# A change to a kernel

A Trainium2 kernel in raw Bass. Each change is traced through the code before it is run; then its result is given, and at the end why.

## The inputs

The reference program's inputs, by name, type and shape:

~~~text
x: float32 [8, 256, 1024]
ctx_4096: float32 [8, 256, 1024]
L0_xattn_Wq: float32 [1024, 1024]
L0_xattn_bq: float32 [1024]
L0_xattn_Wk: float32 [1024, 1024]
L0_xattn_bk: float32 [1024]
L0_ffn_qweight: int32 [128, 1024]
L0_ffn_qzeros: int32 [8, 128]
L0_ffn_scales: float32 [8, 1024]
L0_ffn_bias: float32 [1024]
L0_ffn_g_idx: int32 [1024]
~~~

## The kernel

This version passes the check below. Parts that the changes do not touch are left out, as marked.

~~~python
from contextlib import ExitStack
import concourse.bass as bass
from concourse import mybir
ALU = mybir.AluOpType
ACT = mybir.ActivationFunctionType
AX_X = mybir.AxisListType.X
F32 = mybir.dt.float32
F32R = mybir.dt.float32r
BF16 = mybir.dt.bfloat16
I32 = mybir.dt.int32
P = 128
HALF = 512
EPS = 1e-5
NIB = 4
MASK = (1 << NIB) - 1
QUADRANTS = (0, 32, 64)
def wait(eng, sem, events):
    if not (isinstance(events, int) and events <= 0):
        eng.wait_ge(sem, events)
class Count:
    def __init__(self, sem, start=0):
        self.sem, self.start = sem, start
    def wait(self, eng, events):
        if isinstance(events, int) and events <= 0:
            return
        eng.wait_ge(self.sem, events + self.start)
class Order:
    def __init__(self, eng, sem):
        self.eng, self.sem, self.base, self.k = eng, sem, 0, 0
    def link(self, ins):
        ins.then_inc(self.sem, 1)
        self.k += 1
        self.eng.wait_ge(self.sem, self.base + self.k)
# ... lines 34 to 36 left out
    def enter(self, turn, per_turn):
        self.start, self.per_turn = self.base + self.k, per_turn
        self.base, self.k = self.start + turn * per_turn, 0
    def leave(self, turns):
        assert self.k == self.per_turn, (self.k, self.per_turn)
        self.base, self.k = self.start + turns * self.per_turn, 0
def xattn_ffn_kernel(nc, x, ctx, Wq, bq, Wk, bk, qweight, qzeros, scales, bias, g_idx, out):
    B, S, D = x.shape
    G = scales.shape[0]
    assert ctx.shape == x.shape and S == 2 * P and D == 2 * HALF and bq.shape[0] == D
    NB = D // P
    QT = S // P
    PACK = 32 // NIB
# ... lines 50 to 52 left out
    x_rows = x.rearrange("b (t p) d -> b p t d", p=P)
    ctx_rows = ctx.rearrange("b (t p) d -> b p t d", p=P)
# ... lines 55 to 57 left out
    x1_dram = nc.dram_tensor("x1_scratch", [B * QT, P, D], F32).ap()
    x1_batches = x1_dram.rearrange("(b t) p d -> b p t d", t=QT)
    with ExitStack() as stack:
        def sb(name, shape, dt):
            return stack.enter_context(nc.sbuf_tensor(name, shape, dt))
        def sem(name):
            return stack.enter_context(nc.semaphore(name))
        started = []
        def count(name, start):
            started.append(Count(sem(name), start))
            return started[-1]
        proj_hi = sb("proj_hi", [P, NB, D], F32R)
        proj_lo = sb("proj_lo", [P, NB, D], F32R)
# ... lines 71 to 79 stand in the diff
        tT_hi, tT_lo = part(2, NB), part(3, NB)
        cT_hi, cT_lo = part(4, NB), part(5, NB)
        cn_hi, cn_lo = part(6, QT), part(7, QT)
        yT_hi = [shared[:, (2 * i) * D:(2 * i + 1) * D] for i in range(2)]
        yT_lo = [shared[:, (2 * i + 1) * D:(2 * i + 2) * D] for i in range(2)]
        wf = sb("wf", [P, NB, D], F32)
        xin = sb("xin", [P, QT, D], F32)
        cin = sb("cin", [P, QT, D], F32)
        xres = sb("xres", [P, QT, D], F32)
        prob = sb("prob", [P, QT, S], F32)
        wq_pt = sb("wq_pt", [P, 2 * D], F32R)
        wq_hi = wq_pt[:, 0:D].rearrange("p (c i) -> p c i", c=NB)
        wq_lo = wq_pt[:, D:2 * D].rearrange("p (c i) -> p c i", c=NB)
        pT_hi = wq_pt[:, 0:QT * S].rearrange("p (k q) -> p k q", k=QT)
# ... lines 94 to 100 stand in the diff
        gid = sb("gid", [KT, D], BF16)
        s3 = sb("s3", [KT, D], BF16)
        zz = sb("zz", [KT, D], BF16)
        onehot = sb("onehot", [KT, P], BF16)
# ... lines 105 to 129 stand in the diff
        s_const = sem("constants_made")
        s_wkl = [sem(f"wk_loaded{i}") for i in range(4)]
        s_wkhi, s_wklo = sem("wk_hi"), sem("wk_lo")
        s_wql = [sem(f"wq_loaded{i}") for i in range(2)]
        s_wqhi, s_wqlo, s_wqused = sem("wq_hi"), sem("wq_lo"), sem("wq_used")
        s_m, s_mhi, s_mlo = sem("proj_summed"), sem("proj_hi_done"), count("proj_lo_done", 6)
        s_wcol, s_urow, s_ucol = sem("wcol_done"), sem("urow_copied"), sem("ucol_summed")
        s_bhl, s_tbl, s_oh = sem("bias_parts"), sem("tables_made"), sem("onehot_made")
        s_g, s_w = sem("gathered"), count("weights_half_made", 1)
        s_u, s_wr, s_wrow, s_cons = sem("u_summed"), sem("wrow_summed"), sem("wrow_copied"), sem("u_beta_done")
        s_x0, s_xl, s_stat, s_rstd, s_xn = sem("first_x_loaded"), sem("x_loaded"), sem("ln_stats"), sem("ln_rstd"), sem("xn_done")
        s_xtr, s_xhi, s_xlo = sem("xn_transposed"), sem("xT_hi_done"), sem("xT_lo_done")
        s_cl, s_ctr, s_chi, s_clo = sem("ctx_loaded"), sem("ctx_transposed"), sem("cT_hi_done"), sem("cT_lo_done")
        s_t, s_thi, s_tlo = sem("t_step"), sem("tT_hi_done"), sem("tT_lo_done")
        s_sc, s_eb, s_e = sem("scored"), sem("exp_bias"), sem("exp_done")
        s_ptr, s_phi, s_plo = sem("prob_transposed"), sem("pT_hi_done"), sem("pT_lo_done")
        s_cnhi, s_cnlo = sem("cn_hi_done"), sem("cn_lo_done")
        s_pv, s_x1, s_xrl, s_x1st = count("pv_summed", 1), count("x1_done", 1), sem("xres_loaded"), count("x1_stored", 1)
        s_dot = sem("row_terms")
# ... lines 149 to 151 left out
        s_ystat, s_yrstd, s_yn, s_yb = sem("y_stats"), sem("y_rstd"), sem("yn_done"), sem("x1_plus_bias")
# ... lines 153 to 155 left out
        s_dve, s_act, s_pool = sem("vector_order"), sem("scalar_order"), sem("gpsimd_order")
        s_pass = sem("wait_passed")
        wk_stage = [cin[:, 0, :], cin[:, 1, :], xin[:, 0, :], xin[:, 1, :]]
        wq_stage = [xres[:, i, :].rearrange("p (c i) -> p c i", c=NB) for i in range(2)]
        y_slot = [xin[:, 0, :], xin[:, 1, :], cin[:, 0, :], cin[:, 1, :]]
        yn_slot = [wrow[:, :], xres[:, 0, :]]
# ... lines 162 to 168 stand in the diff
        qz = wf[0:G, 2, 0:P].bitcast(I32)
        qz_n = wf[0:G, 6, :].bitcast(I32)
        LOOP_M = NB // 2 - 1
        UNROLL = 4
# ... lines 173 to 184 stand in the diff
                sp.sem_inc(c.sem, c.start)
            def load_wq(b, slot):
                sp.dma_start(wq_stage[slot], wq_rows[:, :, bass.ds(b * P, P)]).then_inc(s_wql[slot], 16)
            load_wq(0, 0)
            for c in range(NB):
                if c == 0:
                    for r, row in enumerate((bq, bk)):
                        sp.dma_start(bcols[:, r, :], row.rearrange("(p c) -> p c", c=NB)).then_inc(s_small, 16)
# ... lines 193 to 199 stand in the diff
                             ).then_inc(s_tab[0], 16)
                sp.dma_start(sc_f[q:q + G, :], scales).then_inc(s_tab[1], 16)
            sp.dma_start(qz, qzeros).then_inc(s_tab[2], 16)
            sp.dma_start(packed, qweight).then_inc(s_tab[2], 16)
            sp.dma_start(x_first, x_rows[0]).then_inc(s_x0, 16)
            sp.wait_ge(s_wklo, NB)
            sp.dma_start(xin[:, :, :], x_rows[1]).then_inc(s_xl, 16)
            sp.dma_start(cin[:, :, :], ctx_rows[0]).then_inc(s_cl, 16)
            def wq_turn(b, slot):
                sp.wait_ge(s_wqlo, 2 * b + 2)
                load_wq(b + 2, slot)
# ... lines 211 to 244 stand in the diff
            s_x1st.wait(sp, 16 * (B - 1))
            sp.dma_start(xres[:, :, :], x_rows[B - 1]).then_inc(s_xrl, 16)
            s_x1.wait(sp, 4 * B)
            sp.dma_start(x1_batches[B - 1], xres[:, :, :]).then_inc(s_x1st.sem, 16)
            s_x1st.wait(sp, 16 * B)
            sp.dma_start(bias_rows, bias.rearrange("(o n) -> o n", o=1).broadcast_to([P, D])).then_inc(s_bias, 16)
            def tile(k, j, ahead):
                if ahead:
# ... lines 253 to 265 left out
        def _(pool):
            order = Order(pool, s_pool)
            order.link(pool.memset(ident[:, :], 0.0))
            pool.affine_select(out=ident[:, :], in_=ident[:, :], compare_op=ALU.not_equal, fill=1.0,
                               base=0, pattern=[[-1, P]], channel_multiplier=1).then_inc(s_const, 1)
            pool.memset(power[:, :], -0.5).then_inc(s_const, 1)
            pool.memset(bhl_wide[:, 2 * NB:].bitcast(F32), 0.0).then_inc(s_const, 1)
            pool.memset(ones2[:, :], 1.0).then_inc(s_const, 1)
            pool.memset(gid_i, 0).then_inc(s_const, 1)
            pool.memset(sc_f, 0.0).then_inc(s_const, 1)
            pool.memset(zz[:, :], 0.0).then_inc(s_const, 1)
            order.link(pool.memset(pidi[:, :], 0))
            for q in QUADRANTS:
                order.link(pool.iota(pidi[q:q + G, :], [[0, 1]], base=0, channel_multiplier=1))
            pool.sem_inc(s_const, 1)
            def rsqrt(n, stat, var, done, made):
                pool.wait_ge(stat, n)
                pool.tensor_tensor(made, var, power[:, 0:made.shape[1]], ALU.pow).then_inc(done, 1)
            pool.wait_ge(s_tab[1], 16 * len(QUADRANTS))
            order.link(pool.tensor_tensor(sc_f, sc_f, sc_f, ALU.add))
            order.link(pool.tensor_copy(s3[:, :], sc_f))
            for lo, hi in ((32, 64), (64, KT), (64, KT)):
                order.link(pool.tensor_tensor(sc_f[lo:hi, :], sc_f[lo:hi, :], s3[lo:hi, :], ALU.subtract))
                order.link(pool.tensor_copy(s3[lo:hi, :], sc_f[lo:hi, :]))
            pool.sem_inc(s_tbl, 1)
# ... lines 291 to 312 stand in the diff
                                   ALU.subtract).then_inc(s_wlo[1], 1)
            def add_bias(t, j):
                pool.wait_ge(s_yn, t + 1)
                pool.tensor_tensor(y_slot[j], y_slot[j], bias_rows, ALU.add).then_inc(s_yb, 1)
            tile_rsqrt(1)
            pool.wait_ge(s_bias, 16)
            def tile(k, j, ahead=True):
                add_bias(UNROLL * k + j, j)
                if ahead:
                    tile_rsqrt(UNROLL * k + j + 2)
            with pool.Fori(0, LOOP_F) as k:
# ... lines 324 to 328 left out
        def _(act):
# ... lines 330 to 339 left out
            for c in range(NB):
                if c == 1:
                    wq_split(0, 0, 16, 1, first=True)
                if c == 0:
                    act.wait_ge(s_small, 32)
                    copy(bhl[:, :, 0], bcols[:, 0, :]).then_inc(s_bhl, 1)
                    for i in range(2):
                        copy(wk_hi[:, :, D + i], bcols[:, 1, :]).then_inc(s_bhl, 1)
                act.wait_ge(s_wkl[c % 4], 16 * (c // 4 + 1))
                copy(wk_hi[:, c, 0:D], wk_stage[c % 4]).then_inc(s_wkhi, 1)
            def proj(k, par, last=False):
# ... lines 351 to 354 left out
                for n in range(3):
                    act.wait_ge(s_m, 3 * b + n + 1)
                    cols = slice(n * SEG, min((n + 1) * SEG, D))
                    copy(proj_hi[:, b, cols], bank[3 * par + n][:, 0:cols.stop - cols.start]).then_inc(s_mhi, 1)
            with act.Fori(0, LOOP_M) as k:
# ... lines 360 to 362 left out
            proj(LOOP_M, 1, last=True)
            def x_hi(b, u):
                act.wait_ge(s_xtr, NU * b + u + 1)
                wait(act, s_t, NB * (b - 1) + 2 * u + 2)
                copy(flat(xT_hi[:, blocks(u), :]), bank[5][:, :]).then_inc(s_xhi, 1)
            def c_hi(b, u):
                act.wait_ge(s_ctr, NU * b + u + 1)
# ... lines 370 to 375 stand in the diff
            def first_after(i):
                if i < 3:
                    x_hi(0, i + 1)
                if i == 0:
                    for h in range(2):
                        act.wait_ge(s_wr, h + 1)
                        copy(wrow[:, h * HALF:(h + 1) * HALF], bank[4 + 3 * h][:, :]).then_inc(s_wrow, 1)
            def p_hi(b):
                act.wait_ge(s_ptr, b + 1)
                s_pv.wait(act, 4 * b)
                copy(pT_hi.rearrange("p k q -> p (k q)"), bank[4][:, :]).then_inc(s_phi, 1)
            def exps(b):
                act.wait_ge(s_eb, b + 1)
                wait(act, s_ptr, b)
                s_x1.wait(act, 4 * b)
                for q in range(QT):
                    act.activation(prob[:, q, :], bank[4][:, q * S:(q + 1) * S], ACT.Exp, bias=ebias[:, q:q + 1],
                                   scale=SCALE, accum_out=esum[:, q:q + 1]).then_inc(s_e, 1)
# ... lines 394 to 407 stand in the diff
                act.wait_ge(s_t, NB * b + NB)
                if first:
                    act.wait_ge(s_cons, 2)
# ... lines 411 to 419 stand in the diff
                act.wait_ge(s_cl, 16 * (b + 1))
# ... lines 421 to 431 stand in the diff
                    s_ff.wait(act, 2 * (t - 1))
                    copy(yT_hi[par][:, h * HALF:(h + 1) * HALF], y_bank[par][h][:, :]).then_inc(s_yhi, 1)
            w_hi(0)
            y_hi(0, 0)
            p_hi(B - 1)
            for t in range(1, NB // 2):
                w_hi(t)
            with act.Fori(0, LOOP_F) as k:
# ... lines 440 to 444 left out
        def _(dve):
            order = Order(dve, s_dve)
# ... lines 447 to 452 left out
            def wk_split(c):
                dve.wait_ge(s_wkhi, c + 1)
                low(wk_lo[:, c, 0:D], wk_stage[c % 4], wk_hi[:, c, 0:D], s_wklo)
            wq_split(0, 0, 0)
            for c in range(NB):
                if c == 1:
                    wq_split(0, 0, 1)
                if c == 0:
                    dve.wait_ge(s_bhl, 3)
                    low(bhl[:, :, 1], bcols[:, 0, :], bhl[:, :, 0], s_bhl)
# ... lines 463 to 482 stand in the diff
                dve.tensor_scalar(onehot[:, :], gid_t[:, t, :], pid[:, 0:1], None, ALU.is_equal).then_inc(s_oh, 1)
                if isinstance(t, int) and t == 0:
                    dve.wait_ge(s_xtr, NU)
                order.link(dve.tensor_single_scalar(wf[:, t, :].bitcast(I32), packed, MASK, ALU.bitwise_and))
                if not isinstance(t, int) or t < NB - 1:
                    order.link(dve.tensor_single_scalar(packed, packed, NIB, ALU.logical_shift_right))
            def weights(t, h):
                cols = slice(h * HALF, (h + 1) * HALF)
                dve.wait_ge(s_g, 2 * t + h + 1)
                order.link(dve.scalar_tensor_tensor(out=wf[:, t, cols], in0=wf[:, t, cols].bitcast(I32), scalar=0.0,
                                                    in1=bank[4][:, :], op0=ALU.not_equal, op1=ALU.subtract))
                dve.tensor_tensor(wf[:, t, cols], wf[:, t, cols], bank[7][:, :], ALU.mult).then_inc(s_w.sem, 1)
            def proj(k, par, last=False):
# ... lines 496 to 499 left out
                for n in range(3):
                    dve.wait_ge(s_mhi, 3 * b + n + 1)
                    cols = slice(n * SEG, min((n + 1) * SEG, D))
                    width = cols.stop - cols.start
                    if n == 2:
                        dve.tensor_copy(wcol[:, bass.ds(b, 1)], bank[3 * par + n][:, width:width + 1]).then_inc(s_wcol, 1)
                    low(proj_lo[:, b, cols], bank[3 * par + n][:, 0:width], proj_hi[:, b, cols], s_mlo.sem)
# ... lines 507 to 509 left out
            def x_of(b):
                return x_first if isinstance(b, int) and b == 0 else xin[:, :, :]
            def ln_stats(b):
                if isinstance(b, int) and b == 0:
                    dve.wait_ge(s_x0, 16)
                else:
                    dve.wait_ge(s_xl, 16 * b)
                src = x_of(b)
                for t in range(QT):
                    for h in range(2):
                        ins = dve.bn_stats(stats[:, t, h, :], src[:, t, h * HALF:(h + 1) * HALF])
                order.link_apart(ins, s_pass)
                for t in range(QT):
                    ins = dve.bn_aggr(mv[:, t, :], stats[:, t, :, :].rearrange("p h s -> p (h s)"))
                order.link(ins)
                dve.tensor_scalar(mv[:, :, 1], mv[:, :, 1], EPS, None, ALU.add).then_inc(s_stat, 1)
            def ln_apply(b):
                dve.wait_ge(s_rstd, b + 1)
                for t in range(QT):
                    dve.tensor_scalar(x_of(b)[:, t, :], x_of(b)[:, t, :], mv[:, t, 0:1], rstd[:, t:t + 1],
                                      ALU.subtract, ALU.mult).then_inc(s_xn, 1)
            ln_stats(0)
            ln_apply(0)
# ... lines 533 to 538 stand in the diff
                low(flat(xT_lo[:, blocks(u), :]), bank[5][:, :], flat(xT_hi[:, blocks(u), :]), s_xlo)
            def c_lo(b, u):
                dve.wait_ge(s_chi, NU * b + u + 1)
                low(flat(cT_lo[:, blocks(u), :]), bank[6][:, :], flat(cT_hi[:, blocks(u), :]), s_clo)
            def p_lo(b):
                dve.wait_ge(s_phi, b + 1)
                low(pT_lo.rearrange("p k q -> p (k q)"), bank[4][:, :], pT_hi.rearrange("p k q -> p (k q)"), s_plo)
# ... lines 546 to 554 stand in the diff
                    x_lo(0, i + 1)
                if i == 1:
                    dve.wait_ge(s_ucol, 1)
                    dve.tensor_copy(ucol[:, :], bank[6][:, 0:2 * NB].rearrange("p (j two) -> p j two", two=2)[:, :, 0]
                                    ).then_inc(s_cons, 1)
                    dve.tensor_copy(bsum[:, 1:2], bank[6][:, 2 * NB:2 * NB + 1]).then_inc(s_cons, 1)
                    dve.wait_ge(s_cons, 3)
                    dve.wait_ge(s_wrow, 2)
                    row_terms(0)
            def softmax_bias(b):
# ... lines 565 to 568 left out
                dve.scalar_tensor_tensor(out=ebias[:, :], in0=ccur[:, :], scalar=SCALE, in1=nmax[:, :],
                                         op0=ALU.mult, op1=ALU.add).then_inc(s_eb, 1)
            def residual(b, g, last=False):
                if g == 0:
                    dve.wait_ge(s_e, QT * (b + 1))
                    order.link(dve.reciprocal(rsum[:, :], esum[:, :]))
                    dve.wait_ge(s_xrl, 16 * (b + 1))
                q, cols = g // 2, slice(g % 2 * HALF, (g % 2 + 1) * HALF)
                s_pv.wait(dve, 4 * b + g + 1)
                dve.scalar_tensor_tensor(out=xres[:, q, cols], in0=pv_bank(g, last)[:, :], scalar=rsum[:, q:q + 1],
                                         in1=xres[:, q, cols], op0=ALU.mult, op1=ALU.add).then_inc(s_x1.sem, 1)
            def y_stats(t, j, turn):
                dve.wait_ge(s_yl[j], 16 * (turn + 1))
                for h in range(2):
                    ins = dve.bn_stats(stats[:, 0, h, :], y_slot[j][:, h * HALF:(h + 1) * HALF])
                order.link_apart(ins, s_pass)
                order.link(dve.bn_aggr(mv[:, 0, :], stats[:, 0, :, :].rearrange("p h s -> p (h s)")))
                dve.tensor_scalar(mv[:, 0, 1:2], mv[:, 0, 1:2], EPS, None, ALU.add).then_inc(s_ystat, 1)
            def y_apply(t, j):
                dve.wait_ge(s_yrstd, t + 1)
                wait(dve, s_ytr, 2 * (t - 1))
# ... lines 590 to 623 stand in the diff
                                             scalar=ucol[:, j:j + 1], in1=tT_hi[:, j, :].bitcast(F32),
# ... lines 625 to 645 stand in the diff
            def y_lo(t, par):
                for h in range(2):
                    dve.wait_ge(s_yhi, 2 * t + h + 1)
                    cols = slice(h * HALF, (h + 1) * HALF)
                    low(yT_lo[par][:, cols], y_bank[par][h][:, :], yT_hi[par][:, cols], s_ylo.sem)
            w_lo(0)
            y_lo(0, 0)
            p_lo(B - 1)
# ... lines 654 to 658 left out
            s_x1st.wait(dve, 16 * B)
            y_apply(1, 1)
            def tile(k, j, ahead=2):
# ... lines 662 to 668 left out
                for h in range(2):
                    s_ff.wait(dve, 2 * t + h + 1)
                    cols = slice(h * HALF, (h + 1) * HALF)
                    dve.tensor_tensor(y_slot[j][:, cols], bank[2 * (j % 2) + h][:, :], y_slot[j][:, cols],
                                      ALU.add).then_inc(s_o.sem, 1)
# ... lines 674 to 681 left out
        def _(pe):
# ... lines 683 to 686 left out
            def gather(t, h):
                cols = slice(h * HALF, (h + 1) * HALF)
                if isinstance(t, int) and t == 0 and h == 0:
                    pe.wait_ge(s_tbl, 2)
                    pe.wait_ge(s_wrow, 2)
                if h == 0:
                    pe.wait_ge(s_oh, t + 1)
                    wait(pe, s_plo, t)
                    s_x1.wait(pe, 4 * (t - 1))
                s_w.wait(pe, 2 * t + h)
                pe.matmul(bank[4][:, :], onehot[:, :], zz[:, cols], start=True, stop=True)
                pe.matmul(bank[7][:, :], onehot[:, :], s3[:, cols], start=True, stop=True).then_inc(s_g, 1)
            def proj(k, par):
                b = 2 * k + par
                for c in range(NB):
# ... lines 702 to 706 left out
                    for n in range(3):
                        cols = slice(n * SEG, (n + 1) * SEG)
                        if c == 0:
                            s_mlo.wait(pe, 3 * (b - 2) + n + 1)
                        ins = three(bank[3 * par + n][:, 0:SEG], wq_hi[:, c, :], wq_lo[:, c, :],
                                    wk_hi[:, c, cols], wk_lo[:, c, cols], c == 0, c == NB - 1)
                        if c == NB - 1:
                            ins.then_inc(s_m, 1)
                        elif c == 3 and n == 2:
                            ins.then_inc(s_wqused, 1)
            with pe.Fori(0, LOOP_M) as k:
                proj(k, 0)
# ... lines 719 to 734 stand in the diff
                if i == 0:
                    pe.wait_ge(s_const, 7)
                    pe.wait_ge(s_wcol, NB)
                    pe.wait_ge(s_cons, 1)
                    pe.wait_ge(s_urow, 2)
                    for n in range(NB):
                        ins = pe.matmul(bank[4 + 3 * (n // 4)][:, n % 4 * P:(n % 4 + 1) * P],
                                        wcol[:, n:n + 1].broadcast_to([P, P]), ident[:, :], start=True, stop=True)
                        if n % 4 == 3:
                            ins.then_inc(s_wr, 1)
                    for n in range(NB):
                        pe.matmul(bank[6][:, 2 * n:2 * n + 2], urow[:, n * P:(n + 1) * P], ones2[0:2, :],
                                  start=True, stop=True)
                    pe.matmul(bank[6][:, 2 * NB:2 * NB + 2], bsum[:, 0:1].broadcast_to([P, P]), ones2[:, :],
                              start=True, stop=True).then_inc(s_ucol, 1)
            def x_tr(b, u):
                src = x_first if isinstance(b, int) and b == 0 else xin
                if u == 0:
                    pe.wait_ge(s_xn, QT * (b + 1))
# ... lines 754 to 759 stand in the diff
                        ins = pe.transpose(bank[5][:, o:o + P], src[:, t, f:f + P], ident[:, :])
                ins.then_inc(s_xtr, 1)
            def c_tr(b, u):
                if u == 0:
                    pe.wait_ge(s_cl, 16 * (b + 1))
                    s_x1.wait(pe, 4 * (b - 1))
                    pe.wait_ge(s_cons, 3)
                wait(pe, s_clo, NU * b + u)
                for i in range(2):
                    for t in range(QT):
                        o, f = i * S + t * P, (2 * u + i) * P
                        ins = pe.transpose(bank[6][:, o:o + P], cin[:, t, f:f + P], ident[:, :])
                ins.then_inc(s_ctr, 1)
            def p_tr(b):
                pe.wait_ge(s_e, QT * (b + 1))
                for kt in range(QT):
                    for q in range(QT):
                        o = kt * S + q * P
                        ins = pe.transpose(bank[4][:, o:o + P], prob[:, q, kt * P:(kt + 1) * P], ident[:, :])
                ins.then_inc(s_ptr, 1)
            def pv(b, last=False):
                pe.wait_ge(s_plo, b + 1)
                pe.wait_ge(s_cnlo, 4 * (b + 1))
                s_w.wait(pe, 2 * NB if last else 2 * b + 4)
                for g in range(4):
# ... lines 785 to 791 stand in the diff
                    ins.then_inc(s_pv.sem, 1)
            def scores(b):
                pe.wait_ge(s_clo, NU * (b + 1))
                s_w.wait(pe, 2 * b + 2)
                for j in range(NB):
                    pe.wait_ge(s_tlo, NB * b + j + 1)
                    for q in range(QT):
                        qs = slice(q * P, (q + 1) * P)
# ... lines 800 to 808 stand in the diff
                    for j in range(NB):
                        js = slice(j * P, (j + 1) * P)
                        ins = three(bank[j // 2][:, j % 2 * S:(j % 2 + 1) * S], proj_hi[:, i, js], proj_lo[:, i, js],
                                    xT_hi[:, i, :], xT_lo[:, i, :], i == 0 and j % 2 == 0, i == NB - 1)
# ... lines 813 to 836 stand in the diff
                for h in range(2):
                    for n in range(4):
                        ins = pe.transpose(y_bank[par][h][:, n * P:(n + 1) * P],
                                           yn_slot[par][:, (4 * h + n) * P:(4 * h + n + 1) * P], ident[:, :])
                    ins.then_inc(s_ytr, 1)
            s_x1.wait(pe, 4 * (B - 1))
            y_tr(0, 0)
            p_tr(B - 1)
            pv(B - 1, last=True)
            def ffn(k, j, ahead=True):
                t, par = UNROLL * k + j, j % 2
                for h in range(2):
                    cols = slice(h * HALF, (h + 1) * HALF)
                    s_o.wait(pe, 2 * (t - 2) + h + 1)
                    for n in range(NB):
# ... lines 852 to 856 left out
                        ins = three(bank[2 * par + h][:, :], yT_hi[par][:, ns], yT_lo[par][:, ns],
                                    proj_hi[:, n, cols], proj_lo[:, n, cols], n == 0, n == NB - 1)
                    ins.then_inc(s_ff.sem, 1)
                    if h == 0 and ahead:
                        if j == 0 and not isinstance(k, int):
                            s_x1.wait(pe, 4 * B)
# ... lines 863 to 883 left out
~~~

## The check

Each version is built for the chip and then run in the instruction-level simulator with its race detector on. The run must end, and the outputs must be finite and agree with the reference within bounds. A version can fail by a data race, a semaphore race, a deadlock, NaN or inf, wrong values, a read of memory that it has not written, or a refusal by the build. The simulator fills memory that was never written with NaN and refuses most reads of bytes that still belong to an earlier tile. The race detector takes semaphore waits and drains, with what follows from them, as order. Queue order serves between TensorE's matmuls and transposes, except in the row-tile case below; on another engine it does not order a compute instruction's write after an earlier compute instruction's read, whatever the distance. It also counts as data races, when nothing orders them, two engines on one PSUM bank and 32-partition quadrant, reads included; two matmuls from different row tiles of one tiling mode into one bank and quadrant; and two Pool instructions in which different Q7 cores both read or both write the same 16 partitions, the cores being counted from each operand's start partition. A wait on an engine's compute instruction covers its earlier compute instructions. Most reads of SBUF or PSUM bytes last written under another tensor's name are refused, padding included.

## Change 1, to the kernel above

~~~diff
--- before.py
+++ after.py
@@ -71,9 +71,10 @@
         DW = D + 2
         SEG = DW // 3
         shared = sb("shared", [P, 2 * NB * DW], F32R)
-        def part(n, *dims):
-            v = shared[:, n * 2 * D:(n + 1) * 2 * D]
-            return v.rearrange("p (a n) -> p a n", a=dims[0])
+        def part(n, blocks):
+            return shared[:, n * 2 * D:(n + 1) * 2 * D].rearrange("p (a n) -> p a n", a=blocks)
+        def flat(v):
+            return v.rearrange("p a n -> p (a n)")
         wk_hi = shared[:, 0:NB * DW].rearrange("p (c j) -> p c j", c=NB)
         wk_lo = shared[:, NB * DW:2 * NB * DW].rearrange("p (c j) -> p c j", c=NB)
         xT_hi, xT_lo = part(0, NB), part(1, NB)
@@ -94,7 +95,7 @@
         pT_lo = wq_pt[:, D:D + QT * S].rearrange("p (k q) -> p k q", k=QT)
         wrow = sb("wrow", [P, D], F32)
         packed = wf[:, NB - 1, :].bitcast(I32)
-        junk = wf[:, NB - 2, :]
+        junk = sb("junk", [P, HALF], F32)
         x_first = wf[:, 0:QT, :]
         urow = wf[0:2, 3, :]
         KT = QUADRANTS[-1] + G
@@ -105,25 +106,17 @@
         ident = sb("ident", [P, P], F32)
         pid = sb("pid", [KT, 1], F32)
         pidi = sb("pidi", [KT, 1], I32)
-        bcols = sb("bcols", [P, 2, NB], F32)
+        bcols = prob[:, 0, 0:2 * NB].rearrange("p (two c) -> p two c", two=2)
         bhl_wide = sb("bhl", [P, 2 * NB + P - 2], F32R)
         bhl = bhl_wide[:, 0:2 * NB].rearrange("p (c two) -> p c two", two=2)
         ucol = sb("ucol", [P, NB], F32)
         wcol = sb("wcol", [P, NB], F32)
-        bb = sb("bb", [P, NB], F32)
         bsum = sb("bsum", [P, 2], F32)
         stats = sb("stats", [P, QT, 2, 6], F32)
         mv = sb("mv", [P, QT, 2], F32)
-        rstd = sb("rstd", [P, QT], F32)
-        power = sb("power", [P, QT], F32)
-        cnew = sb("cnew", [P, QT], F32)
-        ccur = sb("ccur", [P, QT], F32)
-        rmax = sb("rmax", [P, QT], F32)
-        nmax = sb("nmax", [P, QT], F32)
-        ebias = sb("ebias", [P, QT], F32)
-        esum = sb("esum", [P, QT], F32)
-        rsum = sb("rsum", [P, QT], F32)
-        ones2 = sb("ones2", [P, 2], F32)
+        pairs = sb("pairs", [P, 11, 2], F32)
+        rstd, power, ccur, rmax, nmax, ebias, esum, rsum, ones2 = (pairs[:, i, :] for i in range(9))
+        cdot = pairs[:, 9:11, :]
         bank = [stack.enter_context(nc.psum_tensor(f"bank{i}", [P, HALF], F32)) for i in range(8)]
         s_small = sem("small_loaded")
         s_tab = [sem(f"table_loaded{i}") for i in range(3)]
@@ -162,7 +155,7 @@
         bias_rows = xres[:, 1, :]
         y_bank = [[bank[5], bank[6]], [bank[7], bank[4]]]
         def pv_bank(g, last):
-            return bank[7] if g % 2 == 0 else bank[3 if last else 6]
+            return bank[((7, 3, 2) if last else (7, 6, 5))[g % 3]]
         gid_i = wf[0:KT, 4, :].bitcast(I32)
         gid_f = wf[0:KT, 3, :]
         sc_f = wf[0:KT, 5, :]
@@ -173,12 +166,10 @@
         LOOP_F = TILES // UNROLL - 1
         block = stack.enter_context(nc.Block())
         NU = NB // 2
-        x_unit_after = {2: 0, 4: 1, 6: 2}
+        x_unit_after = {5: 0, 6: 1, 7: 2}
         c_unit_after = {3: 0, 4: 1, 5: 2, 6: 3}
         def blocks(u):
             return slice(2 * u, 2 * u + 2)
-        def flat(v):
-            return v.rearrange("p a n -> p (a n)")
         @block.sync
         def _(sp):
             for c in started:
@@ -193,7 +184,8 @@
                 if c >= 4:
                     sp.wait_ge(s_wklo, c - 3)
                 sp.dma_start(wk_stage[c % 4], wk_rows[:, c, :]).then_inc(s_wkl[c % 4], 16)
-            load_wq(1, 1)
+                if c == 5:
+                    load_wq(1, 1)
             sp.wait_ge(s_const, 6)
             for q in QUADRANTS:
                 sp.dma_start(gid_i[q:q + G, :], g_idx.rearrange("(o n) -> o n", o=1).broadcast_to([G, D])
@@ -211,34 +203,29 @@
             with sp.Fori(0, LOOP_M) as k:
                 wq_turn(2 * k, 0)
                 wq_turn(2 * k + 1, 1)
-            def load_x(b):
-                wait(sp, s_xtr, NU * b)
-                wait(sp, s_dot, b)
-                sp.dma_start(xin[:, :, :], x_rows[b]).then_inc(s_xl, 16)
-            def batch(b, ahead=2):
-                if not (isinstance(b, int) and b == 0):
-                    s_x1st.wait(sp, 16 * (b - 1))
-                    sp.dma_start(xres[:, :, :], x_rows[b - 1]).then_inc(s_xrl, 16)
-                if ahead == 2:
-                    load_x(b + 2)
-                if ahead == 0:
-                    sp.wait_ge(s_xtr, NU * B)
-                    sp.wait_ge(s_dot, B)
+            def batch(b, last=False):
+                s_x1st.wait(sp, 16 * (b - 1))
+                sp.dma_start(xres[:, :, :], x_rows[b - 1]).then_inc(s_xrl, 16)
+                sp.wait_ge(s_xtr, NU * (b + 1))
+                sp.wait_ge(s_dot, b + 1)
+                if last:
                     for t in range(2):
                         sp.dma_start(y_slot[t], x1_dram[t]).then_inc(s_yl[t], 16)
-                if not (isinstance(b, int) and b == 0):
-                    s_x1.wait(sp, 4 * b)
-                    sp.dma_start(x1_batches[b - 1], xres[:, :, :]).then_inc(s_x1st.sem, 16)
-                if ahead >= 1:
-                    sp.wait_ge(s_cnlo, 4 * b + 4)
-                    sp.wait_ge(s_ctr, NU * b + NU)
-                    sp.dma_start(cin[:, :, :], ctx_rows[b + 1]).then_inc(s_cl, 16)
+                else:
+                    sp.dma_start(xin[:, :, :], x_rows[b + 1]).then_inc(s_xl, 16)
+                s_x1.wait(sp, 4 * b)
+                sp.dma_start(x1_batches[b - 1], xres[:, :, :]).then_inc(s_x1st.sem, 16)
+                if not last:
+                    load_ctx(b + 1)
+            def load_ctx(b):
+                sp.wait_ge(s_cnlo, 4 * b)
+                sp.wait_ge(s_ctr, NU * b)
+                sp.dma_start(cin[:, :, :], ctx_rows[b]).then_inc(s_cl, 16)
+            load_ctx(1)
             sp.wait_ge(s_wqlo, 2 * NB)
-            batch(0)
-            with sp.Fori(1, B - 2) as b:
+            with sp.Fori(1, B - 1) as b:
                 batch(b)
-            batch(B - 2, ahead=1)
-            batch(B - 1, ahead=0)
+            batch(B - 1, last=True)
             sp.wait_ge(s_cnlo, 4 * B)
             sp.wait_ge(s_ctr, NU * B)
             sp.dma_start(y_slot[2], x1_dram[2]).then_inc(s_yl[2], 16)
@@ -291,22 +278,20 @@
             pool.wait_ge(s_const, 7)
             rsqrt(1, s_stat, mv[:, :, 1], s_rstd, rstd[:, :])
             rsqrt(2, s_stat, mv[:, :, 1], s_rstd, rstd[:, :])
-            def batch(b, ahead=2):
+            def tile_rsqrt(t):
+                rsqrt(t + 1, s_ystat, mv[:, 0, 1:2], s_yrstd, rstd[:, 0:1])
+            def ctx_lo(b):
                 for h in range(2 * QT):
                     kt, cols = h // 2, slice(h % 2 * HALF, (h % 2 + 1) * HALF)
                     pool.wait_ge(s_cnhi, QT * b + kt + 1)
                     pool.tensor_tensor(cn_lo[:, kt, cols], cin[:, kt, cols], cn_hi[:, kt, cols].bitcast(F32),
                                        ALU.subtract).then_inc(s_cnlo, 1)
-                    if h == 1 and ahead == 2:
-                        rsqrt(b + 3, s_stat, mv[:, :, 1], s_rstd, rstd[:, :])
-            batch(0)
-            with pool.Fori(1, B - 2) as b:
-                batch(b)
-            batch(B - 2, ahead=1)
-            def tile_rsqrt(t):
-                rsqrt(t + 1, s_ystat, mv[:, 0, 1:2], s_yrstd, rstd[:, 0:1])
+            ctx_lo(0)
+            with pool.Fori(1, B - 1) as b:
+                rsqrt(b + 2, s_stat, mv[:, :, 1], s_rstd, rstd[:, :])
+                ctx_lo(b)
             tile_rsqrt(0)
-            batch(B - 1, ahead=0)
+            ctx_lo(B - 1)
             for t in range(NB // 2, NB):
                 pool.wait_ge(s_whi[1], t - 3)
                 pool.tensor_tensor(proj_lo[:, t, :], wf[:, t, :], proj_hi[:, t, :].bitcast(F32),
@@ -370,6 +355,7 @@
                 wait(act, s_sc, b)
                 copy(flat(cT_hi[:, blocks(u), :]), bank[6][:, :]).then_inc(s_chi, 1)
             x_hi(0, 0)
+            act.wait_ge(s_tbl, 2)
             act.wait_ge(s_u, 1)
             for h in range(2):
                 copy(urow[:, h * HALF:(h + 1) * HALF], bank[6 + h][0:2, :]).then_inc(s_urow, 1)
@@ -394,14 +380,14 @@
             def w_hi(t):
                 s_w.wait(act, 2 * t + 2)
                 copy(proj_hi[:, t, :], wf[:, t, :]).then_inc(s_whi[t // 4], 1)
-            def batch(b, ahead=2):
-                first = isinstance(b, int) and b == 0
+            def batch(b, first=False, last=False):
                 for i in range(NB):
                     if first:
                         first_after(i)
-                    if i == 1 and not first:
+                    elif i == 1:
                         p_hi(b - 1)
-                    if ahead and i in x_unit_after:
+                        x_hi(b, NU - 1)
+                    if not last and i in x_unit_after:
                         x_hi(b + 1, x_unit_after[i])
                     if i in c_unit_after:
                         c_hi(b, c_unit_after[i])
@@ -411,9 +397,7 @@
                 for j in range(NB):
                     act.activation(tT_hi[:, j, :], bank[j // 2][:, j % 2 * S:(j % 2 + 1) * S], ACT.Identity,
                                    bias=ucol[:, j:j + 1]).then_inc(s_thi, 1)
-                if ahead:
-                    x_hi(b + 1, NU - 1)
-                if not ahead:
+                if last:
                     for t in range(NB // 2, NB):
                         w_hi(t)
                 s_pv.wait(act, 4 * b)
@@ -421,11 +405,10 @@
                 for kt in range(QT):
                     copy(cn_hi[:, kt, :], cin[:, kt, :]).then_inc(s_cnhi, 1)
                 exps(b)
-            batch(0)
-            with act.Fori(1, B - 2) as b:
+            batch(0, first=True)
+            with act.Fori(1, B - 1) as b:
                 batch(b)
-            batch(B - 2, ahead=1)
-            batch(B - 1, ahead=0)
+            batch(B - 1, last=True)
             def y_hi(t, par):
                 for h in range(2):
                     act.wait_ge(s_ytr, 2 * t + h + 1)
@@ -463,20 +446,8 @@
                     for i in range(2):
                         low(wk_lo[:, :, D + i], bcols[:, 1, :], wk_hi[:, :, D + i], s_bhl)
                 wk_split(c)
-            order.link(dve.tensor_tensor(bb[:, :], bcols[:, 0, :], bcols[:, 1, :], ALU.mult))
-            dve.tensor_reduce(bsum[:, 0:1], bb[:, :], AX_X, ALU.add).then_inc(s_cons, 1)
-            dve.wait_ge(s_const, 8)
-            order.link(dve.tensor_copy(pid[:, :], pidi[:, :]))
-            dve.wait_ge(s_tab[0], 16 * len(QUADRANTS))
-            order.link(dve.tensor_scalar(gid_f, gid_i, 0.0, float(G), ALU.is_lt, ALU.mult))
-            order.link(dve.tensor_tensor(gid_f, gid_f, gid_i, ALU.add))
-            order.link(dve.tensor_scalar(gid[:, :], gid_f, 0.0, float(G - 1), ALU.max, ALU.min))
-            dve.wait_ge(s_tab[2], 32)
-            zn = qz_n.rearrange("g (c s) -> g c s", s=PACK)
-            for s in range(PACK):
-                ins = dve.tensor_scalar(zn[:, :, s], qz, NIB * s, MASK, ALU.logical_shift_right, ALU.bitwise_and)
-            order.link(ins)
-            dve.tensor_scalar(zz[0:G, :], qz_n, 2.0, 0.5, ALU.add, ALU.mult).then_inc(s_tbl, 1)
+            order.link(dve.tensor_tensor(junk[:, 0:NB], bcols[:, 0, :], bcols[:, 1, :], ALU.mult))
+            dve.tensor_reduce(bsum[:, 0:1], junk[:, 0:NB], AX_X, ALU.add).then_inc(s_cons, 1)
             gid_t = gid[:, :].rearrange("g (q t) -> g t q", t=PACK)
             def pick(t):
                 wait(dve, s_g, 2 * t)
@@ -533,6 +504,18 @@
             proj(LOOP_M, 0)
             ln_stats(1)
             ln_apply(1)
+            dve.wait_ge(s_const, 8)
+            order.link(dve.tensor_copy(pid[:, :], pidi[:, :]))
+            dve.wait_ge(s_tab[0], 16 * len(QUADRANTS))
+            order.link(dve.tensor_scalar(gid_f, gid_i, 0.0, float(G), ALU.is_lt, ALU.mult))
+            order.link(dve.tensor_tensor(gid_f, gid_f, gid_i, ALU.add))
+            order.link(dve.tensor_scalar(gid[:, :], gid_f, 0.0, float(G - 1), ALU.max, ALU.min))
+            dve.wait_ge(s_tab[2], 32)
+            zn = qz_n.rearrange("g (c s) -> g c s", s=PACK)
+            for s in range(PACK):
+                ins = dve.tensor_scalar(zn[:, :, s], qz, NIB * s, MASK, ALU.logical_shift_right, ALU.bitwise_and)
+            order.link(ins)
+            dve.tensor_scalar(zz[0:G, :], qz_n, 2.0, 0.5, ALU.add, ALU.mult).then_inc(s_tbl, 1)
             proj(LOOP_M, 1, last=True)
             def x_lo(b, u):
                 dve.wait_ge(s_xhi, NU * b + u + 1)
@@ -546,9 +529,15 @@
             def row_terms(b):
                 dve.wait_ge(s_xn, QT * (b + 1))
                 for t in range(QT):
-                    order.link(dve.tensor_tensor_reduce(junk, x_of(b)[:, t, :], wrow[:, :], 1.0, 0.0,
-                                                        ALU.mult, ALU.add, cnew[:, t:t + 1]))
+                    for h in range(2):
+                        cols = slice(h * HALF, (h + 1) * HALF)
+                        order.link(dve.tensor_tensor_reduce(junk[:, :], x_of(b)[:, t, cols], wrow[:, cols], 1.0, 0.0,
+                                                            ALU.mult, ALU.add, cdot[:, h, t:t + 1]))
                 dve.sem_inc(s_dot, 1)
+            def current_terms(b):
+                wait(dve, s_eb, b)
+                order.link(dve.scalar_tensor_tensor(out=ccur[:, :], in0=cdot[:, 0, :], scalar=bsum[:, 1:2],
+                                                    in1=cdot[:, 1, :], op0=ALU.add, op1=ALU.add))
             x_lo(0, 0)
             def first_after(i):
                 if i < 3:
@@ -590,34 +579,32 @@
                 dve.tensor_scalar(yn_slot[j % 2].rearrange("p (t q) -> p q t", t=PACK),
                                   y_slot[j].rearrange("p (q t) -> p q t", t=PACK), mv[:, 0, 0:1], rstd[:, 0:1],
                                   ALU.subtract, ALU.mult).then_inc(s_yn, 1)
-            def batch(b, ahead=2):
-                first = isinstance(b, int) and b == 0
-                def current_terms():
-                    wait(dve, s_eb, b)
-                    order.link(dve.tensor_scalar(ccur[:, :], cnew[:, :], bsum[:, 1:2], None, ALU.add))
-                if not first:
-                    current_terms()
-                    if ahead:
-                        row_terms(b + 1)
+            def batch(b, first=False, last=False):
                 for i in range(NB):
                     if first:
                         first_after(i)
-                        if i == 1:
-                            current_terms()
-                            row_terms(1)
-                    if i == 1 and not first:
+                    elif i == 0:
+                        row_terms(b)
+                    elif i == 1:
                         p_lo(b - 1)
-                    if ahead and i in x_unit_after:
+                        x_lo(b, NU - 1)
+                    if i == 1:
+                        current_terms(b)
+                    if not last and i in x_unit_after:
                         x_lo(b + 1, x_unit_after[i])
-                    if i == 2 and not ahead:
-                        y_stats(0, 0, 0)
-                        y_apply(0, 0)
                     if i in c_unit_after:
                         c_lo(b, c_unit_after[i])
                     if i == 3:
                         pick(b)
                     if i in (4, 6):
                         weights(b, (i - 4) // 2)
+                    if i == 3 and not (first or last):
+                        ln_stats(b + 1)
+                    if i == 4 and not (first or last):
+                        ln_apply(b + 1)
+                    if i == 4 and last:
+                        y_stats(0, 0, 0)
+                        y_apply(0, 0)
                 for j in range(NB):
                     dve.wait_ge(s_thi, NB * b + 2 * (j // 2) + 2)
                     dve.scalar_tensor_tensor(out=tT_lo[:, j, :], in0=bank[j // 2][:, j % 2 * S:(j % 2 + 1) * S],
@@ -625,21 +612,15 @@
                                              op0=ALU.add, op1=ALU.subtract).then_inc(s_tlo, 1)
                     if not first and j in (3, 5, 7):
                         residual(b - 1, (j - 3) // 2)
-                if ahead:
-                    x_lo(b + 1, NU - 1)
                 if not first:
                     residual(b - 1, 3)
-                if ahead == 2:
-                    ln_stats(b + 2)
-                    ln_apply(b + 2)
                 softmax_bias(b)
-            batch(0)
-            with dve.Fori(1, B - 2) as b:
-                order.enter(b - 1, 13)
+            batch(0, first=True)
+            with dve.Fori(1, B - 1) as b:
+                order.enter(b - 1, 15)
                 batch(b)
-            order.leave(B - 3)
-            batch(B - 2, ahead=1)
-            batch(B - 1, ahead=0)
+            order.leave(B - 2)
+            batch(B - 1, last=True)
             def w_lo(t):
                 dve.wait_ge(s_whi[0], t + 1)
                 low(proj_lo[:, t, :], wf[:, t, :], proj_hi[:, t, :], s_wlo[0])
@@ -719,16 +700,6 @@
                 proj(k, 1)
             proj(LOOP_M, 0)
             proj(LOOP_M, 1)
-            pe.wait_ge(s_const, 7)
-            for h in range(2):
-                for c in range(NB):
-                    pair = bhl_wide[:, 2 * c:2 * c + P]
-                    cols = slice(h * HALF, (h + 1) * HALF)
-                    pe.matmul(bank[6 + h][:, :], pair, wk_hi[:, c, cols], start=c == 0, stop=False,
-                              skip_group_check=True)
-                    ins = pe.matmul(bank[6 + h][:, :], pair, wk_lo[:, c, cols], start=False, stop=c == NB - 1,
-                                    skip_group_check=True)
-            ins.then_inc(s_u, 1)
             def first_after(i):
                 if i < 3:
                     x_tr(0, i + 1)
@@ -754,6 +725,8 @@
                     if isinstance(b, int) and b == 0:
                         s_mlo.wait(pe, 3 * NB)
                 wait(pe, s_xlo, NU * b + u)
+                if u == NU - 1:
+                    s_x1.wait(pe, 4 * (b - 1))
                 for i in range(2):
                     for t in range(QT):
                         o, f = i * S + t * P, (2 * u + i) * P
@@ -785,7 +758,10 @@
                     q, cols = g // 2, slice(g % 2 * HALF, (g % 2 + 1) * HALF)
                     if g == 1 and not last:
                         pe.wait_ge(s_clo, NU * (b + 2))
-                    s_x1.wait(pe, 4 * b + g - 1)
+                    if g == 2 and not last:
+                        pe.wait_ge(s_xlo, NU * B if isinstance(b, int) else NU * (b + 2) + NU - 1)
+                    if g == 3:
+                        s_x1.wait(pe, 4 * b + 1)
                     for kt in range(QT):
                         ins = three(pv_bank(g, last)[:, :], pT_hi[:, kt, q * P:(q + 1) * P], pT_lo[:, kt, q * P:(q + 1) * P],
                                     cn_hi[:, kt, cols], cn_lo[:, kt, cols], kt == 0, kt == QT - 1)
@@ -800,9 +776,19 @@
                         ins = three(bank[4][:, q * S:(q + 1) * S], tT_hi[:, j, qs], tT_lo[:, j, qs],
                                     cT_hi[:, j, :], cT_lo[:, j, :], j == 0 and q == 0, j == NB - 1)
                 ins.then_inc(s_sc, 1)
-            x_tr(0, 0)
-            def batch(b, ahead=2):
-                first = isinstance(b, int) and b == 0
+            pe.wait_ge(s_const, 7)
+            for h in range(2):
+                for c in range(NB):
+                    pair = bhl_wide[:, 2 * c:2 * c + P]
+                    cols = slice(h * HALF, (h + 1) * HALF)
+                    pe.matmul(bank[6 + h][:, :], pair, wk_hi[:, c, cols], start=c == 0, stop=False,
+                              skip_group_check=True)
+                    ins = pe.matmul(bank[6 + h][:, :], pair, wk_lo[:, c, cols], start=False, stop=c == NB - 1,
+                                    skip_group_check=True)
+                if h == 0:
+                    x_tr(0, 0)
+            ins.then_inc(s_u, 1)
+            def batch(b, first=False, last=False):
                 wait(pe, s_tlo, NB * b)
                 for i in range(NB):
                     pe.wait_ge(s_xlo, NU * b + i // 2 + 1)
@@ -813,24 +799,22 @@
                     ins.then_inc(s_t, 1)
                     if first:
                         first_after(i)
-                    if i == 1 and not first:
+                    elif i == 1:
                         p_tr(b - 1)
-                    if ahead and i in x_unit_after:
+                        x_tr(b, NU - 1)
+                    if not last and i in x_unit_after:
                         x_tr(b + 1, x_unit_after[i])
                     if i in c_unit_after:
                         c_tr(b, c_unit_after[i])
                     if i in (4, 6):
                         gather(b, (i - 4) // 2)
-                if ahead:
-                    x_tr(b + 1, NU - 1)
                 if not first:
                     pv(b - 1)
                 scores(b)
-            batch(0)
-            with pe.Fori(1, B - 2) as b:
+            batch(0, first=True)
+            with pe.Fori(1, B - 1) as b:
                 batch(b)
-            batch(B - 2, ahead=1)
-            batch(B - 1, ahead=0)
+            batch(B - 1, last=True)
             def y_tr(t, par):
                 pe.wait_ge(s_yn, t + 1)
                 s_ylo.wait(pe, 2 * (t - 1))
~~~

### Trace

**Step 1. Hunks in order.**
- `part` loses `*dims`; `flat` moves up.
- `junk` leaves `wf` row 6 and becomes its own [P, HALF] tensor.
- `bcols` becomes a view of `prob`; `bb` and `cnew` go; nine small tensors and `cdot` become slices of `pairs`.
- `pv_bank` becomes 7, 6, 5, 7, and 7, 3, 2, 7 for the last batch.
- `x_unit_after` becomes {5:0, 6:1, 7:2}; unit 3 moves to i == 1 of its own batch.
- sync: `load_wq(1, 1)` goes to c == 5; x and ctx loads are rearranged (`s_xl`, `s_cl`, `s_xtr`, `s_dot`).
- gpsimd: rsqrt comes ahead of `ctx_lo`.
- scalar: a new wait on `s_tbl`; x_hi unit 3 moves.
- vector: the table block moves past `ln_apply(1)`; `row_terms` works by halves; the link count goes from 13 to 15.
- tensor: `s_x1` and `s_xlo` waits in `x_tr` and `pv`; `x_tr(0, 0)` goes between the two halves of the u matmuls (banks 6, 7 and 5).

**Step 2. Space, bytes per partition.** proj 65536, shared 2·8·1026·4 = 65664, wf 32768, xin/cin/xres 24576, prob 2048, wq_pt 8192, wrow 4096, junk 2048, gid/s3/zz 6144, onehot 256, ident 512: 211840. The small ones rounded up to 32 are bhl 576, pid 32, pidi 32, ucol 32, wcol 32, bsum 32, stats 96, mv 32, pairs 96, together 960. The total is 212800. The Trainium skill's page on SBUF gives about 208 KiB usable, 212992. It fits, with little to spare.

**Step 3. `bcols` inside `prob`.** Does `exps(0)` overwrite it early? `exps` waits `s_eb` 1, which vector raises after its own `bcols` reads. The scalar reads are earlier and carry `s_bhl`, on which vector waits 3. The scratch `junk[:, 0:NB]` is read by the reduce that bumps `s_cons`, and `dve.wait_ge(s_cons, 3)` stands before `row_terms(0)` writes it. Ordered.

**Step 4. Link count.** The old middle batch has 1 + 2 + 2 (pick) + 2 (weights) + 1 (reciprocal) + 2 (ln_stats) = 10, leaving 3 for the partly hidden `softmax_bias`. The new one has 4 + 1 + 2 + 2 + 1 + 2 + 3 = 15. It agrees with `order.enter(b - 1, 15)`.

**Step 5. Loads and deadlock.** Is x(2) loaded in time? The sync engine's `batch(1)` waits `s_xtr` 8 and `s_dot` 2. `row_terms(1)` runs at i == 0 and `x_tr(1, 3)` at i == 1 of batch 1, both before vector's `ln_stats(2)` at i == 3, which waits `s_xl` 32. Pool has finished `ctx_lo(0)` by then and serves stat 3. `load_ctx(1)` needs `s_cnlo` 4 and `s_ctr` 4, both from batch 0. At c == 5 sync waits `s_wklo` 2, and the splits printed before that are for b = 0, slot 0. The new `s_tbl` 2 wait comes from pool and from vector before `proj(LOOP_M, 1)`; their inputs are table DMAs that need no scalar step after it. No cycle appears.

**Step 6. Bank 5 shared by `x_tr` and `pv` g = 2.** In batch b = 1, units 0 to 2 of x(2) pass through bank 5, and then `pv(0)` g = 2 waits `s_xlo` NU·2 + 3 = 11, so unit 2 has been read. Vector's `x_lo(2, 2)` at i = 7 precedes the residuals, so 11 arrives. In batch 2, `x_tr(2, 3)` waits `s_x1` 4·1, meaning all of `residual(0, ·)`. In the last batch `pv(B-2)` waits NU·B, reached at i = 1. `y_tr(0, 0)` waits 4·(B-1). Every handover of the bank has its semaphore.

**Step 7. Banks 7, 6, 3, 2.** g = 3 reuses bank 7 after 4b + 1, i.e. residual g = 0. For g = 0, `s_w` 2b + 4 covers the weights reads, and `gather` waits 4(t-1) for the older residual. For the last `pv`, banks 3 and 2 are free because `scores` waited all `s_tlo`. `ffn` uses them at j = 1, after the `s_x1` 4·B wait at j = 0. Closed.

**Step 8. `x_tr(0, 0)` between the u halves.** The tensor order is now:
- h = 0: matmuls reading `wk_hi[:, c, 0:512]` and `wk_lo`, into bank 6;
- `x_tr(0, 0)` into bank 5, raising `s_xtr` to 1;
- h = 1: matmuls reading `wk_hi[:, c, 512:1024]` and `wk_lo`, into bank 7;
- `s_u`.

`xT_hi` and `xT_lo` lie in `shared`, on top of `wk_hi`. Who may write them while h = 1 is still reading? Scalar's `x_hi(0, 0)` waits only `s_xtr` 1 (its `s_t` bound is negative and dropped), before its wait on `s_u`. It writes `flat(xT_hi[:, blocks(0), :])`, words 0 to 511 of `shared`. The h = 1 read for c = 0 covers words 512 to 1023. These are disjoint, so the scalar write is safe.

**Step 9. The vector side of the same unit.** `x_lo(0, 0)` waits `s_xhi` 1 and writes `xT_lo` blocks 0 and 1. `part(1, NB)` starts at 1·2·1024 = 2048, so the words are 2048 to 2559. The row pitch of `wk_hi` is DW = 1026, not 1024. The h = 1 matmul for c = 1 reads words 1026 + 512 = 1538 to 1026 + 1023 = 2049. Words 2048 and 2049 are in both.

For c = 2, h = 1 starts at 2052 + 512 = 2564, clear of the write. `wk_lo` starts at 8208, also clear. The overlap is exactly two columns on every partition, from the two extra columns of each row.

Is there an order? The chain is `x_tr(0, 0)` to `s_xtr` 1, `x_hi(0, 0)` to `s_xhi` 1, then vector's write. It begins at an instruction that precedes the h = 1 matmuls in the queue, and a wait on an instruction covers earlier ones only. Nothing printed before `x_lo(0, 0)` on vector waits on `s_u`. Scalar waits on `s_u` only after `x_hi(0, 0)` has already signalled. The helper `low` is left out, but its visible calls name only the increment semaphore, and its other callers wait for themselves. In the old code all u matmuls preceded `x_tr(0, 0)`, so `s_xtr` covered them; the move removes that cover.

So tensor's read of `wk_hi[:, 1, 1022:1024]` and vector's write of `xT_lo[:, 0, 0:2]` are unordered. In time the c = 1 matmul probably finishes first, so values may well be right; the detector judges by order.

**Step 10. Remaining places.** `urow` is `wf` row 3, which `gid_f` also uses; vector reads it in the moved block before `s_tbl`, and the scalar wait on `s_tbl` 2 covers that. `qz_n` in row 6 no longer meets `junk`. `cdot` is rewritten only after `current_terms` is linked.

**Step 11. Weighing.** Space, counts, deadlock and bank handovers close. The unordered pair of step 9 occurs once per run on every schedule, before batch 0, with no semaphore between the two. A data race report is expected there first.

Verdict before the run: it fails with a data race (chance of passing: 5 in 100).

### Result

The version failed with a data race.

~~~text
RaceCondition: Single-core race (core 0)
WRITE(shared) without proper synchronization with prior op READ(shared) which is PE instruction #599, but this WRITE is only synchronized with PE instructions through #596.
Prior Instruction I-2116 :  PE Matmult out=[dt.float32@bank7_set:[[512, 128], [1, 512]]] in=[dt.float32r@shared_set+1538:[[16416, 128], [1, 512]], dt.float32r@bhl_set+2:[[142, 128], [1, 128]]] start_tensor_calc=False stop_tensor_calc=False tile_size=(128, 128) tile_position=(0, 0) 
Current Instruction I-1085 : DVE TensorTensor wait:S[xT_hi_done]>=1 out=[dt.float32r@shared_set+2048:[[16416, 128], [1, 512]]] in=[dt.float32@bank5_set:[[512, 128], [1, 512]], dt.float32@shared_set:[[16416, 128], [1, 512]]] op=AluOpType.subtract  update:S[xT_lo_done]++1
~~~

## Trying a fix

Step 9 found this fault. PE I-2116 is the h = 1, c = 1 matmul, reading `shared` from 1538 for 512 words; DVE I-1085 is `x_lo(0, 0)`, writing from 2048 after `xT_hi_done` 1 alone. Vector has to wait for `s_u` first.

~~~diff
--- before.py
+++ after.py
@@ -539,4 +539,5 @@
                 order.link(dve.scalar_tensor_tensor(out=ccur[:, :], in0=cdot[:, 0, :], scalar=bsum[:, 1:2],
                                                     in1=cdot[:, 1, :], op0=ALU.add, op1=ALU.add))
+            dve.wait_ge(s_u, 1)
             x_lo(0, 0)
             def first_after(i):
~~~

The last u matmul raises `s_u`, and a wait on it covers every earlier TensorE read of `wk_hi` and `wk_lo`, so words 2048 and 2049 are ordered. Those matmuls wait for nothing that vector does after `x_lo(0, 0)`, so no cycle arises; no link count or space changes. The scalar write stays disjoint. The main risk is a second fault in the rearranged batches, especially around left-out lines. Chance of passing: 86 in 100.

The patched version passed the check.

The run confirms that with `dve.wait_ge(s_u, 1)` every check passes; it was not run on a chip. The patch cures the fault by ordering vector's write after the reads. It gives up the overlap of `x_lo(0, 0)` with the second u half and keeps the scalar copy's overlap. A narrower place is a new semaphore raised by the h = 1, c = 1 matmul on `wk_hi`, which is not run.

## Why change 1 failed

The rule is that a wait on a TensorE compute instruction covers that instruction and earlier ones, so a signal taken from `x_tr(0, 0)` says nothing of the u matmuls queued after it. The check counts waits in this way. Before the change, all the u matmuls stood ahead of `x_tr(0, 0)` in the queue, so the chain from `s_xtr` through `s_xhi` to vector's write covered their reads. The Trainium skill's architecture overview says that engines synchronize only through semaphores and calls unsynced access a real hazard. Whether the write could overtake the read on a chip is not run.

The trace in hindsight. The verdict before the run was right, and step 9 decided it. The failing run bears out its inference that the left-out lines add no wait covering the read. Step 4 rests on the left-out `softmax_bias` and `link_apart`, and step 2 on an assumed rounding to 32 bytes and no hidden tensor; the pass of the patched version supports the count and the fit in the simulator. It also supports the bank handovers of steps 6 and 7 there. Step 9's remark that values may well be right is a guess and not run.

To carry over. When a signalling instruction is moved ahead of instructions it used to follow on its engine, recheck every access that its semaphore releases, directly or through another engine, against what those instructions still read or write. Count aliased views in words with each view's own row pitch.
